# A change to a kernel

A Trainium2 kernel in Tile. Each change is traced through the code before it is run; then its result is given, and at the end why.

## The inputs

The reference program's inputs, by name, type and shape:

~~~text
x: float32 [1, 48, 48, 768]
L0_conv_qkv_w: float32 [768, 2304]
L0_conv_qkv_b: float32 [2304]
L0_conv_proj_w: float32 [768, 768]
L0_conv_proj_b: float32 [768]
L0_conv_rel_pos_h: float32 [95, 64]
L0_conv_rel_pos_w: float32 [95, 64]
L0_conv_ln1_g: float32 [768]
L0_conv_ln1_b: float32 [768]
L0_conv_ln2_g: float32 [768]
L0_conv_ln2_b: float32 [768]
L0_conv_mlp_w1: float32 [768, 3072]
L0_conv_mlp_b1: float32 [3072]
L0_conv_mlp_w2: float32 [3072, 768]
L0_conv_mlp_b2: float32 [768]
L1_conv_w1: float32 [2, 8, 96, 96]
L1_conv_b1: float32 [2, 8, 96]
L1_conv_w2: float32 [2, 8, 96, 96]
L1_conv_b2: float32 [2, 8, 96]
~~~

## The kernel

This version passes the check below. Parts that the changes do not touch are left out, as marked.

~~~python
from contextlib import ExitStack
from functools import partial
import concourse.bass as bass
import concourse.tile as tile
from concourse import mybir
from concourse.bass import ds, ts
from concourse._compat import with_exitstack
F32 = mybir.dt.float32
F32R = mybir.dt.float32r
I32 = mybir.dt.int32
AF = mybir.ActivationFunctionType
ALU = mybir.AluOpType
AX = mybir.AxisListType
PSUM = bass.MemoryType.PSUM
DRAM = bass.MemoryType.DRAM
P = 128
HW = 48
T = HW * HW
NT = T // P
C = 768
NC = C // P
HD = 64
SG = 768
FF = 4 * C
FCH = 256
TB = 768
G = 384
NB = 8
BS = C // NB
CH = C // 2
KW = HW // 2 + 1
LAM = 0.01
LOW = -3.0e38
BIG = 1.0e15
V_LN1G, V_LN1B, V_LN2G, V_LN2B, V_QB, V_KB, V_VB, V_B1 = 0, 6, 12, 18, 24, 30, 36, 42
V_N = V_B1 + FF // P
# ... lines 37 to 62 left out
):
    nc = tc.nc
    def balanced_copy(i, dst, src):
        if i % 2:
            nc.scalar.copy(dst, src)
        else:
            nc.vector.tensor_copy(dst, src)
    const = ctx.enter_context(tc.tile_pool(name="const", bufs=1))
    ident = const.tile([P, P], F32, name="ident")
    nc.sync.dma_start(out=ident, in_=c_ident)
    vec = const.tile([P, V_N], F32, name="vec")
    nc.sync.dma_start(out=vec, in_=vecs)
    eps = const.tile([P, 1], F32, name="eps")
    nc.vector.memset(eps, 1e-5)
    ones = const.tile([P, P], F32, name="ones")
    nc.vector.memset(ones, 1.0)
    def col(i):
        return vec[:, i : i + 1]
    dram = ctx.enter_context(tc.tile_pool(name="scratch", bufs=1, space=DRAM))
    z1 = [dram.tile([HW * 2 * KW, CH], F32, name=f"z1_{k}") for k in range(2)]
    z2 = [dram.tile([HW * 2 * KW, CH], F32, name=f"z2_{k}") for k in range(2)]
    q_d = [dram.tile([P, T], F32, name=f"q_d{i}") for i in range(NC)]
    k_d = [dram.tile([P, T], F32, name=f"k_d{i}") for i in range(NC)]
    v_d = dram.tile([T, C], F32, name="v_d")
    oT = dram.tile([C, T], F32, name="oT")
    big1 = ctx.enter_context(tc.tile_pool(name="big1", bufs=1))
    main = big1.tile([P, NT * C], F32, name="main")
    x1 = main.rearrange("p (t c) -> p t c", t=NT)
    shared = big1.tile([P, NC * TB + 9 * G], F32, name="shared")
    xt = shared[:, : NC * TB].rearrange("p (c t) -> p c t", c=NC)
    xs = shared[:, NC * TB :].rearrange("p (k c t) -> p k c t", k=3, c=3)
    def normalise(pool, src, hat=None, made=None):
        stats = pool.tile([P, 2, 6], F32, name="stats")
        for i in range(2):
            nc.vector.bn_stats(stats[:, i, :], src[:, ts(i, C // 2)])
        mv = pool.tile([P, 2], F32, name="mv")
        nc.vector.bn_aggr(mv, stats.rearrange("p a b -> p (a b)"))
        rstd = pool.tile([P, 1], F32, name="rstd")
        nc.scalar.activation(rstd, mv[:, 1:2], AF.Sqrt, bias=eps)
        nc.vector.reciprocal(rstd, rstd)
        if hat is None:
            hat = pool.tile([P, C], F32, name="hat", bufs=4)
        last = nc.vector.tensor_scalar(hat, src, mv[:, 0:1], rstd, ALU.subtract, ALU.mult)
        if made is not None:
            made.append(last)
        return hat
    def transposed(psum, hats, dst, g, gcol, bcol, tag):
        for c in range(NC):
            tp = psum.tile([P, G], F32, name="tp", tag=tag)
            for i, hat in enumerate(hats):
                nc.tensor.transpose(tp[:, ts(i, P)], hat[:, ts(c, P)], ident)
            if c % 2:
                nc.scalar.activation(
                    dst[:, c, ts(g, G)], tp, AF.Identity, bias=col(bcol + c), scale=col(gcol + c)
                )
            else:
                nc.vector.tensor_scalar(
                    dst[:, c, ts(g, G)], tp, col(gcol + c), col(bcol + c), ALU.mult, ALU.add
                )
    def left(eng, a11, a12, a21, a22, s):
        eng.tensor_tensor(s[0], a21, a22, ALU.add)
        eng.tensor_tensor(s[1], s[0], a11, ALU.subtract)
        eng.tensor_tensor(s[2], a12, s[1], ALU.subtract)
        eng.tensor_tensor(a21, a11, a21, ALU.subtract)
    def right(eng, b11, b12, b21, b22, t):
        eng.tensor_tensor(t[0], b12, b11, ALU.subtract)
        eng.tensor_tensor(t[1], b22, t[0], ALU.subtract)
        eng.tensor_tensor(t[2], b21, t[1], ALU.subtract)
        eng.tensor_tensor(b12, b22, b12, ALU.subtract)
    def sums_of_tokens(xt, xs, piece=None):
        b11, b12, b21, b22 = (xt[:, ds(3 * i, 3), ts(j, G)] for i in range(2) for j in range(2))
        t1, t2, t4 = (xs[:, i] for i in range(3))
        steps = ((t1, b12, b11), (t2, b22, t1), (t4, b21, t2), (b12, b22, b12))
        for i, (dst, a, b) in enumerate(steps):
            if piece is None or piece == min(i, 2):
                nc.vector.tensor_tensor(dst, a, b, ALU.subtract)
    def parts_of_tokens(xt, xs, at=slice(None)):
        blocks = [xt[:, ds(3 * i, 3), ts(j, G)] for i, j in ((0, 0), (1, 0), (0, 1), (1, 1))]
        return [a[:, :, at] for a in (*blocks, *(xs[:, i] for i in range(3)))]
    blocks = x.rearrange("(a h b w) c -> a b h w c", h=8, b=3, w=16)
    def by_rows(a):
        return a.rearrange("p (h b w) -> p b h w", h=8, b=3, w=16)
    def by_blocks(a):
        return a.rearrange("p (b h w) -> p b h w", h=8, b=3, w=16)
    with ExitStack() as flag_scope:
        flag_pool = flag_scope.enter_context(tc.tile_pool(name="flag", bufs=1))
        sums = flag_pool.tile([P, NC * (T // G)], F32, name="sums")
        inverse = flag_pool.tile([P, G], F32, name="inverse")
        nc.vector.memset(inverse, 0.0)
        col_parts = flag_pool.tile([P, 2 * T], F32, name="col_parts")
        col_hi, col_lo = (col_parts[:, ts(i, T)].bitcast(F32R) for i in range(2))
        pw = col_parts.rearrange("p (c f) -> p c f", c=NC)
        with ExitStack() as att:
            cst = att.enter_context(tc.tile_pool(name="att_const", bufs=1))
            relT = cst.tile([P, 2, 2, 112], F32, name="relT")
            select = cst.tile([P, 2, P], F32R, name="select")
            r_pool = att.enter_context(tc.tile_pool(name="att_r", bufs=2))
            b_pool = att.enter_context(tc.tile_pool(name="att_b", bufs=3))
            banks = []
            def small_banks(psum, n):
                banks[:] = [psum.tile([P, G], F32, name=f"small{i}") for i in range(n)]
                for bank in banks:
                    nc.vector.memset(bank, 0.0)
            def small_bank():
                banks.append(banks.pop(0))
                return banks[-1]
            copies = [0]
            def two_parts(hi, lo, src):
                both = shared[:, ds(3 * T + (copies[0] % 2) * G, G)]
                copies[0] += 1
                dims = {f"x{i}": k for i, k in enumerate(src.shape[1:])}
                names = " ".join(dims)
                both = both.rearrange(f"p ({names}) -> p {names}", **dims)
                nc.scalar.copy(both, src)
                nc.scalar.copy(hi, src)
                nc.vector.tensor_tensor(lo, both, hi.bitcast(F32), ALU.subtract)
            heads = {}
            def fetch_values(pr):
                nc.sync.dma_start(
                    out=heads[pr][2], in_=v_d[:, ts(pr, P)].rearrange("(k p) f -> p k f", p=P)
                )
            def fetch(pr, pool=None):
                if pool is None:
                    three = [shared[:, ts(i, T)] for i in range(3)]
                else:
                    three = [pool.tile([P, T], F32, name=name) for name in ("qT", "kT", "v")]
                qT, kT, v = three
                nc.sync.dma_start(out=qT, in_=q_d[pr])
                nc.sync.dma_start(out=kT, in_=k_d[pr])
                heads[pr] = qT, kT, v.rearrange("p (k f) -> p k f", k=NT)
            def columns(pr, i):
                qT = heads[pr][0].rearrange("p (c b h w) -> p b w c h", c=6, b=3, h=8)
                ps = small_bank().rearrange("p (w c h) -> p w c h", w=8, h=8)
                for r in range(8):
                    w = 8 * i + r
                    for j in range(2):
                        nc.tensor.matmul(
                            ps[ds(64 * j, HW), r], relT[:, j, 1, 47 - w : 95 - w],
                            qT[:, w // 16, w % 16], start=True, stop=True,
                        )
                hi, lo = (
# ... lines 204 to 210 left out
            def relative(pr, c):
# ... lines 212 to 221 left out
                row_hi = r_pool.tile([P, G], F32R, name="row_hi")
                row_lo = r_pool.tile([P, G], F32R, name="row_lo")
                two_parts(row_hi, row_lo, hp)
                terms = b_pool.tile([P, 3, 3, G], F32R, name="terms")
# ... lines 226 to 239 left out
            def constants():
                nc.vector.memset(relT, 0.0)
                for j in range(2):
                    nc.sync.dma_start(out=relT[ts(j, 64), j], in_=rel)
                nc.vector.tensor_scalar(relT, relT, HD**0.5, None, ALU.mult)
                raw = shared[:, ds(3 * T + 2 * G, 2 * P)].rearrange("p (a k) -> p a k", a=2)
                for j in range(2):
                    nc.sync.dma_start(out=raw[ts(j, 64)], in_=c_select)
                nc.vector.tensor_copy(select, raw)
            def queries_keys_values(qkv):
                size = 0
                def view(*shape):
                    nonlocal size
                    n = 1
                    for k in shape:
                        n *= k
                    size += n
                    a = main[:, ds(size - n, n)]
                    if len(shape) == 2:
                        return a.rearrange("p (a b) -> p a b", b=shape[1])
                    return a.rearrange("p (a b c) -> p a b c", b=shape[1], c=shape[2])
                xt, xs = view(NC, TB), view(3, 3, G)
                pairs = [(view(NC, 2, P), view(3, 3, P)) for _ in range(2)]
                wpool = qkv.enter_context(tc.tile_pool(name="qkv_w", bufs=1))
                stage = qkv.enter_context(tc.tile_pool(name="qkv_out", bufs=7))
                upool = qkv.enter_context(tc.tile_pool(name="qkv_u", bufs=2))
                ln1 = qkv.enter_context(tc.tile_pool(name="ln1", bufs=3))
                psum = qkv.enter_context(tc.tile_pool(name="ps_qkv", bufs=1, space=PSUM))
                small_banks(qkv.enter_context(tc.tile_pool(name="ps_q", bufs=1, space=PSUM)), 2)
                wv = wpool.tile([P, NC, C], F32, name="wv")
                wvs = wpool.tile([P, 3, 3, CH], F32, name="wvs")
                def weights_of_values(k):
                    nc.sync.dma_start(
                        out=wv[:, :, ts(k, CH)],
                        in_=qkv_w[:, ds(2 * C + k * CH, CH)].rearrange("(c p) f -> p c f", p=P),
                    )
                    if k == 0:
                        return
                    left(
                        nc.gpsimd, wv[:, 0:3, :CH], wv[:, 3:6, :CH], wv[:, 0:3, CH:], wv[:, 3:6, CH:],
                        [wvs[:, i] for i in range(3)],
                    )
                def weights_of(pr, slot, behind=None):
                    w, ws = pairs[slot]
                    for i in range(2):
# ... lines 285 to 288 left out
                        if behind is not None:
                            tc.add_manual_dep(
# ... lines 291 to 302 left out
                def arrive(g):
                    x3 = b_pool.tile([P, 3, C], F32, name="x3", tag="terms")
                    for i in range(3):
                        nc.sync.dma_start(out=x3[:, i], in_=blocks[g, i])
                    arrived[g] = x3
                normalised = []
                def normal(t):
                    x3 = arrived[t // 3]
                    normalise(ln1, x3[:, t % 3], x3[:, t % 3], normalised)
                def channels_first(g):
                    x3 = arrived[g]
                    for c0 in range(0, NC, 2):
                        tp = [psum.tile([P, G], F32, name=f"m{c0 % 4 + j}") for j in range(2)]
# ... lines 316 to 328 left out
                def seven(product):
                    bank = [psum.tile([P, G], F32, name=f"m{i}") for i in range(4)]
                    def made(i, k, first):
                        product(bank[i], k, first)
                        return bank[i]
                    m1 = upool.tile([P, G], F32, name="m1")
                    nc.scalar.copy(m1, made(0, 1, True))
                    u = upool.tile([P, G], F32, name="u")
                    nc.vector.tensor_tensor(u, made(1, 6, True), m1, ALU.add)
                    u7 = upool.tile([P, G], F32, name="u7")
# ... lines 339 to 343 left out
                def queries_and_keys(p, pr, w, ws):
# ... lines 345 to 351 left out
                    def product(bank, k, first):
                        a, b = pairs_of[k]
                        for c in range(3):
                            nc.tensor.matmul(
                                bank, a[:, c, :], b[:, c, :], start=(first and c == 0),
                                stop=(c == 2), skip_group_check=not first,
                            )
                    for i, j, bank, other in seven(product):
                        bias = col((V_QB, V_KB)[i - 1] + pr)
                        o = stage.tile([P, G], F32, name="o")
# ... lines 362 to 368 left out
                def values(p, i):
# ... lines 370 to 378 left out
                    def product(bank, k, first):
                        a, b = pairs_of[k]
                        for c in range(3):
                            nc.tensor.matmul(
                                bank, a[:, c, :], b[:, c, :], start=(first and c == 0),
                                stop=(c == 2), skip_group_check=not first,
                            )
                    for k, j, bank, other in seven(product):
                        o = stage.tile([P, G], F32, name="o")
# ... lines 388 to 437 left out
            with tc.manual_schedule(engines={mybir.EngineType.PE, mybir.EngineType.SP}):
                with ExitStack() as qkv:
                    queries_keys_values(qkv)
                psum = att.enter_context(tc.tile_pool(name="ps_att", bufs=1, space=PSUM))
                small_banks(psum, 1)
                kv_b = att.enter_context(tc.tile_pool(name="att_kv_b", bufs=1))
                o_pool = att.enter_context(tc.tile_pool(name="att_o", bufs=2))
                kv = [None, kv_b]
                exps = main.rearrange("p (n j q) -> p n j q", n=18, j=2)
                RUN = 9
                def scores(pr, c, kt, p):
                    qT, kT = heads[pr][:2]
                    a, b = divmod(kt, 3)
                    sp = psum.tile([P, 2, 512], F32, name="sp", bufs=3)
# ... lines 452 to 464 left out
                def products(op, v, kt0, ps, first):
                    for i in range(first, first + 3):
                        for j in range(2):
                            nc.tensor.matmul(
                                op[ts(j, 64)], v[:, kt0 + i, ts(j, 64)], ps[i][:, j, :],
                                start=(kt0 + i == 0), stop=(kt0 + i == NT - 1),
                            )
                def set_aside(op):
                    ot = o_pool.tile([P, G], F32, name="ot")
                    nc.scalar.copy(ot, op)
                    return ot
                def finish(pr, c, acc, ot):
# ... lines 477 to 482 left out
                    rden = o_pool.tile([P, G], F32, name="rden", bufs=1)
# ... lines 484 to 490 left out
                    o = o_pool.tile([P, G], F32, name="o")
# ... lines 492 to 496 left out
                for n, (pr, c, u) in enumerate(runs):
# ... lines 498 to 503 left out
                    if u == 0:
                        acc = o_pool.tile([P, 2, G], F32, name="acc")
# ... lines 506 to 535 left out
                    if u == 0:
                        op = psum.tile([P, G], F32, name="op")
# ... lines 538 to 543 left out
        ln2 = flag_scope.enter_context(tc.tile_pool(name="ln2", bufs=4))
        for i in range(4):
            ln2.tile([P, C], F32, name="hat")
        pj = flag_scope.enter_context(tc.tile_pool(name="proj", bufs=6))
        def residual(t):
            nc.sync.dma_start(out=x1[:, t, :], in_=x[ts(t, P), :])
            nc.gpsimd.tensor_tensor(x1[:, t, :], x1[:, t, :], pb, ALU.add)
        def outputs(t, og=None):
            if og is None:
                og = pj.tile([P, NC, P], F32, name="og")
            nc.sync.dma_start(out=og, in_=oT[:, ts(t, P)].rearrange("(c p) t -> p c t", p=P))
            return og
        def projected(psum, t, og):
            for k in range(2):
                pp = psum.tile([P, CH], F32, name="pp", tag="o")
                for c in range(NC):
                    nc.tensor.matmul(
                        pp, og[:, c, :], pw[:, c, ts(k, CH)], start=(c == 0), stop=(c == NC - 1)
                    )
                half = x1[:, t, ts(k, CH)]
                nc.vector.tensor_tensor(half, pp, half, ALU.add)
        EARLY = NT // 2
        with tc.tile_pool(name="ps_flag", bufs=1, space=PSUM) as psum, tc.tile_pool(
            name="ps_early", bufs=2, space=PSUM
        ) as psum_early, tc.manual_schedule(engines={mybir.EngineType.PE}):
            early = {t: outputs(t) for t in range(3)}
            pb = pj.tile([P, C], F32, name="pb", bufs=1)
            nc.sync.dma_start(out=pb, in_=proj_b[0, :].partition_broadcast(P))
            b2 = pj.tile([P, C], F32, name="b2_early", bufs=1)
# ... lines 573 to 575 left out
            total = flag_pool.tile([P, 2], F32, name="total")
            nc.vector.tensor_reduce(total[:, 0:1], sums, AX.X, ALU.add)
            nc.vector.tensor_reduce(total[:, 1:2], inverse, AX.X, ALU.add)
            within = flag_pool.tile([P, 2], F32, name="within")
            nc.vector.tensor_scalar(within, total, BIG, None, ALU.is_lt)
            both = flag_pool.tile([P, 1], F32, name="both")
            nc.vector.tensor_tensor(both, within[:, 0:1], within[:, 1:2], ALU.mult)
            for t in range(1, EARLY):
                if t == 2:
                    line = psum.tile([1, P], F32, name="line")
                    nc.tensor.transpose(line, both, ident)
                    all_f = flag_pool.tile([1, 1], F32, name="all_f")
                    nc.vector.tensor_reduce(all_f, line, AX.X, ALU.min)
                    all_i = flag_pool.tile([1, 1], I32, name="all_i")
# ... lines 590 to 596 left out
        with tc.If(safe < 1):
            with ExitStack() as att:
                xnT = main.rearrange("p (c t) -> p c t", c=NC)
                with tc.tile_pool(name="g_ln1", bufs=3) as ln1, tc.tile_pool(
                    name="g_ps_ln1", bufs=2, space=PSUM
                ) as psum:
                    for g in range(T // G):
                        hats = []
                        for i in range(3):
                            xi = ln1.tile([P, C], F32, name="g_xt")
# ... lines 607 to 609 left out
                psum = att.enter_context(tc.tile_pool(name="ps_gen", bufs=2, space=PSUM))
                cst = att.enter_context(tc.tile_pool(name="gen_const", bufs=1))
                w_pool = att.enter_context(tc.tile_pool(name="gen_w", bufs=1))
                q_pool = att.enter_context(tc.tile_pool(name="gen_q", bufs=1))
                p_pool = att.enter_context(tc.tile_pool(name="gen_p", bufs=2))
                s_pool = att.enter_context(tc.tile_pool(name="gen_s", bufs=2))
                relT = cst.tile([HD, 2, 112], F32, name="g_relT")
                nc.sync.dma_start(out=relT, in_=rel)
                kb = cst.tile([P, NC], F32, name="g_kb")
# ... lines 619 to 622 left out
                for pr in range(NC):
                    w3 = []
                    for n, name in enumerate(("g_wq", "g_wk", "g_wv")):
                        w = w_pool.tile([P, NC, P], F32, name=name)
# ... lines 627 to 632 left out
                    vb = w_pool.tile([P, P], F32, name="g_vb")
                    nc.sync.dma_start(out=vb, in_=v_b[0, ts(pr, P)].partition_broadcast(P))
                    for g in range(T // G):
                        kp = psum.tile([P, G], F32, name="g_kp", tag="m")
# ... lines 637 to 649 left out
                    for g in range(T // G):
                        vp = psum.tile([P, 3, P], F32, name="g_vp", tag="m")
# ... lines 652 to 660 left out
                    for sg in range(T // SG):
                        q_aug = [
                            q_pool.tile([112, SG], F32, name=f"q_aug{j}", tag=f"q_aug{j}", bufs=2)
                            for j in range(2)
                        ]
                        for i in range(2):
                            qp = psum.tile([P, G], F32, name="qp", tag="m")
# ... lines 668 to 672 left out
                            nc.scalar.activation(
                                q_aug[0][0:64, ts(i, G)], qp[0:64, :], AF.Identity,
                                bias=vec[0:64, V_QB + pr : V_QB + pr + 1],
                            )
                            nc.vector.tensor_scalar(
                                q_aug[1][0:64, ts(i, G)], qp[64:128, :],
                                vec[64:128, V_QB + pr : V_QB + pr + 1], None, ALU.add,
                            )
                        for i in range(2):
                            hp = psum.tile([P, G], F32, name="g_hp", tag="m")
                            for r in range(8):
                                h = sg * 16 + i * 8 + r
                                for j in range(2):
                                    nc.tensor.matmul(
                                        hp[ts(j, 64), ts(r, HW)],
                                        relT[:, 0, 47 - h : 111 - h],
                                        q_aug[j][0:64, ds((i * 8 + r) * HW, HW)],
                                        start=True, stop=True,
                                    )
                            nc.scalar.copy(q_aug[0][64:112, ts(i, G)], hp[0:48, :])
                            nc.vector.tensor_copy(q_aug[1][64:112, ts(i, G)], hp[64:112, :])
                        rwT = q_pool.tile([P, SG], F32, name="rwT")
                        q_by_w = [q.rearrange("p (h w) -> p w h", w=HW) for q in q_aug]
                        rwT_by_w = rwT.rearrange("p (h w) -> p w h", w=HW)
                        for i in range(2):
                            wp = psum.tile([P, 24, 16], F32, name="g_wp", tag="m")
                            for r in range(24):
                                w = i * 24 + r
                                for j in range(2):
                                    nc.tensor.matmul(
                                        wp[ts(j, 64), r, :],
                                        relT[:, 1, 47 - w : 111 - w],
                                        q_by_w[j][0:64, w, :],
                                        start=True, stop=True,
                                    )
                            balanced_copy(i, rwT_by_w[:, ts(i, 24), :], wp)
                        rw = q_pool.tile([P, SG // P, P], F32, name="rw")
                        for i in range(2):
                            rp = psum.tile([P, 3, P], F32, name="g_rp", tag="m")
                            for k in range(3):
                                nc.tensor.transpose(rp[:, k, :], rwT[:, ts(3 * i + k, P)], ident)
                            balanced_copy(i, rw[:, ts(i, 3), :], rp)
                        for j in range(2):
                            for qt in range(SG // P):
                                s = p_pool.tile([P, T], F32, name="s")
                                mx = s_pool.tile([P, T // G], F32, name="mx")
# ... lines 719 to 721 left out
                                for g in range(T // G):
                                    sp = psum.tile([P, G], F32, name="g_sp", tag="s")
                                    nc.tensor.matmul(
                                        sp, q_aug[j][:, ts(qt, P)], k_aug[j][:, ts(g, G)],
                                        start=True, stop=True,
                                    )
                                    nc.vector.tensor_tensor_reduce(
                                        s[:, ts(g, G)].rearrange("p (a b) -> p a b", b=HW),
                                        sp.rearrange("p (a b) -> p a b", b=HW),
                                        by_col, 1.0, LOW, ALU.add, ALU.max, mx[:, g : g + 1],
                                    )
                                nmx = s_pool.tile([P, 1], F32, name="nmx")
                                nc.vector.tensor_reduce(nmx, mx, AX.X, ALU.max, negate=True)
                                den = s_pool.tile([P, 1], F32, name="g_den")
                                nc.scalar.activation(s, s, AF.Exp, bias=nmx, accum_out=den)
                                rden = s_pool.tile([P, 1], F32, name="rden")
                                nc.vector.reciprocal(rden, den)
                                diag = s_pool.tile([P, P], F32, name="diag")
                                nc.gpsimd.tensor_scalar(diag, ident, rden, None, ALU.mult)
                                op = psum.tile([P, P], F32, name="g_op", tag="o")
                                for kg in range(NT // 3):
                                    tp = psum.tile([P, 3, P], F32, name="tpp", tag="t")
                                    for i in range(3):
                                        nc.tensor.transpose(tp[:, i, :], s[:, ts(3 * kg + i, P)], ident)
                                    pT = s_pool.tile([P, 3, P], F32, name="pT", bufs=4)
                                    balanced_copy(kg, pT, tp)
                                    for i in range(3):
                                        kt = 3 * kg + i
# ... lines 750 to 753 left out
                                bp = psum.tile([P, P], F32, name="bp", tag="m")
                                nc.tensor.matmul(bp, ones, diag, start=True, stop=True)
                                rows = slice(64 * j, 64 * j + 64)
                                bc = s_pool.tile([P, P], F32, name="bc")
                                nc.scalar.copy(bc[rows, :], bp[rows, :])
                                ot = s_pool.tile([P, P], F32, name="ot_g")
                                nc.vector.tensor_tensor(ot[rows, :], op[rows, :], bc[rows, :], ALU.mult)
                                nc.sync.dma_start(
                                    out=oT[ds(pr * P + 64 * j, 64), ds(sg * SG + qt * P, P)],
                                    in_=ot[rows, :],
                                )
            with tc.tile_pool(name="g_ps_proj", bufs=2, space=PSUM) as psum:
# ... lines 766 to 771 left out
        with tc.tile_pool(name="ps_proj", bufs=2, space=PSUM) as psum:
            hats = []
            for t in range(EARLY, NT):
                projected(psum, t, later[t] if t in later else outputs(t))
                n = t - EARLY
                if n < 6:
                    hats.append(normalise(ln2, x1[:, n, :]))
                    nc.gpsimd.tensor_tensor(x1[:, n, :], x1[:, n, :], b2, ALU.add)
                if n in (2, 5):
                    transposed(psum, hats, xt, n // 3, V_LN2G, V_LN2B, tag="t")
                    hats = []
                if n == 5:
                    sums_of_tokens(xt, xs)
    turn = ctx.enter_context(tc.tile_pool(name="turn", bufs=6))
    first_loads = []
    def load_frequencies(half, k0):
        rows = z1[half].rearrange("(r k) c -> r k c", k=KW)
        tiles = []
        for k in range(k0, min(k0 + 4, KW), 2):
            n = min(2, KW - k)
            zi = turn.tile([P, C], F32, name="zi", tag="turn")
            zi = zi[: 2 * HW].rearrange("p (k c) -> p k c", c=CH)
            nc.sync.dma_start(out=zi[:, :n], in_=rows[:, k : k + n, :])
            tiles.append(zi)
        return tiles
    with ExitStack() as mlp:
        bias = mlp.enter_context(tc.tile_pool(name="mlp_const", bufs=1))
        b2 = bias.tile([P, C], F32, name="b2")
        nc.sync.dma_start(out=b2, in_=mlp_b2[0, :].partition_broadcast(P))
        rows_dft = bias.tile([P, 6, 2 * 2 * KW], F32, name="rows_dft")
        nc.sync.dma_start(out=rows_dft, in_=c_rows)
        psum = mlp.enter_context(tc.tile_pool(name="ps_mlp", bufs=1, space=PSUM))
        hpool = mlp.enter_context(tc.tile_pool(name="mlp_h", bufs=2))
        upool = mlp.enter_context(tc.tile_pool(name="mlp_u", bufs=2))
        wpool = mlp.enter_context(tc.tile_pool(name="mlp_w", bufs=2))
        n_f = FF // FCH
        kept = {}
        def hidden(p, n):
            w = wpool.tile([P, NC, FCH], F32, name="w1")
# ... lines 811 to 813 left out
            ws = wpool.tile([P, 3, 3, P], F32, name="w1s")
            a11, a12, a21, a22 = (w[:, ds(3 * j, 3), ts(i, P)] for i in range(2) for j in range(2))
            left(nc.gpsimd, a11, a12, a21, a22, [ws[:, i] for i in range(3)])
            v = wpool.tile([P, 2, C], F32, name="w2")
# ... lines 818 to 820 left out
            vs = wpool.tile([P, 3, CH], F32, name="w2s")
            right(
                nc.gpsimd, v[:, 0, :CH], v[:, 0, CH:], v[:, 1, :CH], v[:, 1, CH:],
                [vs[:, i] for i in range(3)],
            )
            h = hpool.tile([P, 2, TB], F32, name="hT")
            hs = hpool.tile([P, 3, G], F32, name="hs", bufs=1)
            kept[p, n] = h, hs, v, vs
            bank = [psum.tile([P, G], F32, name=f"h{i}") for i in range(4)]
            def product(i, a, b, start):
                for c in range(3):
                    nc.tensor.matmul(
                        bank[i], a[:, c, :], b[:, c, :],
                        start=(start and c == 0), stop=(c == 2), skip_group_check=not start,
                    )
            def gelu(i, k, src):
                nc.scalar.activation(
                    h[:, i, ts(k, G)], src, AF.Gelu, bias=col(V_B1 + 2 * n + i)
                )
            def summed(src, other, name, bufs=2):
                t = upool.tile([P, G], F32, name=name, bufs=bufs)
                nc.vector.tensor_tensor(t, src, other, ALU.add)
                return t
            b11, b21, t3, b22, t1, t2, t4 = parts_of_tokens(xt, xs)
            s1, s2, s4 = (ws[:, i] for i in range(3))
            product(0, a11, b11, True)
            m1 = upool.tile([P, G], F32, name="m1")
            nc.scalar.copy(m1, bank[0])
            product(1, s2, t2, True)
            u = summed(bank[1], m1, "u")
            yield
            product(2, a21, t3, True)
            u7 = summed(bank[2], u, "u7")
            product(3, s1, t1, True)
            gelu(1, 1, summed(bank[3], u7, "c", 3))
            yield
# ... lines 857 to 868 left out
        def added(p, n, i):
            h, hs, v, vs = kept[p, n]
            bank = [psum.tile([P, CH], F32, name=f"o{k}") for k in range(4)]
            if n == 0:
                acc[i] = upool.tile([P, CH], F32, name=f"acc{i}", bufs=1)
# ... lines 874 to 876 left out
            s1, s2, s4 = (hs[:, k, ts(i, P)] for k in range(3))
            b11, t3, b21, b22 = (v[:, f, ts(k, CH)] for f in range(2) for k in range(2))
            t1, t2, t4 = (vs[:, k] for k in range(3))
            t = 2 * (p * 3) + i
            x11, x12, x21, x22 = (
                x1[:, t + 3 * j, ts(k, CH)] for j in range(2) for k in range(2)
            )
            def product(k, a, b, start, *into):
                nc.tensor.matmul(bank[k], a, b, start=start, stop=True, skip_group_check=not start)
                for dst in into:
                    nc.vector.tensor_tensor(dst, bank[k], dst, ALU.add)
            nc.tensor.matmul(bank[0], a11, b11, start=True, stop=True)
            if n == 0:
                nc.vector.tensor_copy(acc[i], bank[0])
            else:
                nc.vector.tensor_tensor(acc[i], bank[0], acc[i], ALU.add)
            product(1, s2, t2, True, acc[i])
            product(2, s3, t3, True, x22)
            product(3, s1, t1, True, x22)
            product(0, a12, b21, False, x11)
            product(2, a22, t4, False, x21)
            product(3, s4, b22, False, x12)
            if n == n_f - 1:
                nc.vector.tensor_tensor(x21, x21, acc[i], ALU.add)
                nc.gpsimd.tensor_tensor(x12, x12, acc[i], ALU.add)
                nc.gpsimd.tensor_tensor(x22, x22, acc[i], ALU.add)
        def rows_forward(p):
            for k in range(2):
                for g in (2 * p, 2 * p + 1):
                    for a, parts in enumerate(((0,), (1, 2), (3, 4), (5,))):
                        zp = psum.tile([2 * 2 * KW, CH], F32, name="zp", tag=f"o{a}")
                        for b in parts:
                            nc.tensor.matmul(
                                zp, rows_dft[:, b, :], x1[:, 3 * g + b // 2, ts(k, CH)],
                                start=(b == parts[0]), stop=(b == parts[-1]),
                            )
                        zt = turn.tile([2 * 2 * KW, CH], F32, name="zt", bufs=8)
                        if p < 2:
                            nc.scalar.copy(zt, zp)
                        else:
                            balanced_copy(a, zt, zp)
                        nc.sync.dma_start(out=z1[k][ts(4 * g + a, 4 * KW), :], in_=zt)
                if (p, k) == (2, 0):
                    first_loads.extend(load_frequencies(0, k0) for k0 in (0, 4))
        hats = {}
        def normalised(p, i):
            t = 6 * p + i
            hats[i] = turn.tile([P, C], F32, name="hat2", tag="turn")
            normalise(upool, x1[:, t, :], hats[i])
            nc.gpsimd.tensor_tensor(x1[:, t, :], x1[:, t, :], b2, ALU.add)
        def turned(piece):
            for i in range(4 * piece, 4 * piece + 4):
                j, c = divmod(i, NC)
                tp = psum.tile([P, G], F32, name="tp2", tag=f"h{i % 4}")
                for k in range(3):
                    nc.tensor.transpose(tp[:, ts(k, P)], hats[3 * j + k][:, ts(c, P)], ident)
                nc.scalar.activation(
                    xt[:, c, ts(j, G)], tp, AF.Identity, bias=col(V_LN2B + c), scale=col(V_LN2G + c)
                )
        with tc.manual_schedule(engines={mybir.EngineType.PE}):
# ... lines 937 to 952 left out
    with ExitStack() as sp:
        psum = sp.enter_context(tc.tile_pool(name="ps_spec", bufs=2, space=PSUM))
        cst = sp.enter_context(tc.tile_pool(name="spec_const", bufs=1))
        zin = sp.enter_context(tc.tile_pool(name="spec_in", bufs=2))
        mid = sp.enter_context(tc.tile_pool(name="spec_mid", bufs=2))
        size = 0
        def view(rows, *shape):
            nonlocal size
            n = 1
            for k in shape:
                n *= k
            size += n
            names = "abc"[: len(shape)]
            dims = dict(zip(names, shape))
            return shared[:rows, ds(size - n, n)].rearrange(
                f"p ({' '.join(names)}) -> p {' '.join(names)}", **dims
            )
# ... lines 970 to 972 left out
        a1n = view(BS, NB, BS)
        irows = view(4 * KW, 6, P)
        icols = view(2 * HW, 2 * HW)
        cols = view(2 * HW, 2 * HW)
        d1 = cst.tile([BS, 2, NB], F32, name="d1")
# ... lines 978 to 986 left out
        nc.sync.dma_start(out=icols, in_=c_icols)
        nc.sync.dma_start(out=irows, in_=c_irows)
        nc.vector.tensor_scalar(a1n, a1[:, 1], -1.0, None, ALU.mult)
        z2_h = [z.rearrange("(r k) c -> r k c", k=KW) for z in z2]
        NBH = NB // 2
        def by_k(a):
            return a.rearrange("p (k h) -> p k h", h=HW)
        class Unit:
            def __init__(self, half, k0):
                self.half, self.k0 = half, k0
                self.nk = min(4, KW - k0)
                self.n = self.nk * HW
                self.zz = []
            def load(self):
                self.zi = first_loads.pop(0) if first_loads else load_frequencies(self.half, self.k0)
            def columns(self, i):
                if i == 0:
                    self.xf = mid.tile([BS, NBH, 2, 4, HW], F32, name="xf")
                if i >= self.nk:
                    return
                fp = psum.tile([BS, NBH, 2, HW], F32, name="fp", tag="f")
                for b in range(NBH):
                    nc.tensor.matmul(
                        fp[:, b].rearrange("p t h -> p (t h)"), self.zi[i // 2][:, i % 2, ts(b, BS)], cols,
                        start=True, stop=True,
                    )
                balanced_copy(i, self.xf[:, :, :, i, :], fp)
            def first(self, i):
                if i == 0:
                    self.o1 = mid.tile([BS, NBH, 4, 3, HW], F32, name="o1")
                b = NBH * self.half + i
                re, im = (
                    self.xf[:, i, t, : self.nk, :].rearrange("p k h -> p (k h)") for t in range(2)
                )
                lp = psum.tile([BS, 2, 4 * HW], F32, name="lp", tag="l")
                for t, (wr, wi) in enumerate(
                    ((a1[:, 0, b], a1n[:, b]), (a1[:, 1, b], a1[:, 0, b]))
                ):
                    nc.tensor.matmul(lp[:, t, : self.n], wr, re, start=True, stop=False)
                    nc.tensor.matmul(lp[:, t, : self.n], wi, im, start=False, stop=True)
                nc.vector.tensor_scalar(
                    self.o1[:, i, : self.nk, 1], by_k(lp[:, 0, : self.n]), d1[:, 0, b : b + 1], 0.0,
                    ALU.add, ALU.max,
                )
                nc.scalar.activation(
                    self.o1[:, i, : self.nk, 2], by_k(lp[:, 1, : self.n]), AF.Relu,
                    bias=d1[:, 1, b : b + 1],
                )
                nc.gpsimd.tensor_scalar(
                    self.o1[:, i, : self.nk, 0], self.o1[:, i, : self.nk, 2], -1.0, None, ALU.mult
                )
            def second(self, i):
                if i >= self.nk:
                    return
                zz = mid.tile([2 * HW, NBH, BS], F32, name="zz", bufs=10)
                self.zz.append(zz)
                blocks_at = NBH * self.half
                mp = psum.tile([2 * HW, NBH, BS], F32, name="mp2", tag="m")
                for e in range(NBH):
                    for t in range(2):
# ... lines 1047 to 1049 left out
                        )
                nc.vector.tensor_tensor(zz, mp, d2[:, ds(blocks_at, NBH)], ALU.add)
                flat = zz.rearrange("p n o -> p (n o)")
                cl = mid.tile([2 * HW, CH], F32, name="cl", bufs=3)
                nc.vector.tensor_scalar(cl, flat, LAM, -LAM, ALU.min, ALU.max)
                nc.gpsimd.tensor_tensor(flat, flat, cl, ALU.subtract)
            def back(self, i):
# ... lines 1057 to 1059 left out
                if i % 2 == 0:
                    self.y = mid.tile([2 * HW, 2, CH], F32, name="y", bufs=3)
                yp = psum.tile([2 * HW, CH], F32, name="yp", tag="y")
                nc.tensor.matmul(
                    yp, icols, zz.rearrange("p n o -> p (n o)"), start=True, stop=True
                )
                balanced_copy(i, self.y[:, i % 2, :], yp)
                if i % 2 or i == self.nk - 1:
                    n = i % 2 + 1
                    nc.sync.dma_start(
                        out=z2_h[self.half][:, ds(self.k0 + i + 1 - n, n), :], in_=self.y[:, :n]
                    )
        def rows_back(half, g):
            zo = zin.tile([4 * KW, 4, CH], F32, name="zo", bufs=3)
            nc.sync.dma_start(
                out=zo, in_=z2[half][ts(g, 16 * KW), :].rearrange("(a p) c -> p a c", a=4)
            )
            yield
            for i in range(3):
                yt = mid.tile([P, CH], F32, name="yt", bufs=4)
                rp = psum.tile([P, CH], F32, name="rps", tag="f")
                for e in range(2):
                    nc.tensor.matmul(
                        rp, irows[:, 2 * i + e, :], zo[:, i + e, :], start=(e == 0), stop=(e == 1)
                    )
                nc.vector.tensor_tensor(yt, rp, x1[:, 3 * g + i, ts(half, CH)], ALU.add)
                nc.sync.dma_start(out=out[ts(3 * g + i, P), ts(half, CH)], in_=yt)
                yield
        units = [Unit(half, k0) for half in range(2) for k0 in range(0, KW, 4)]
        ends = [[rows_back(half, g) for g in range(T // G)] for half in range(2)]
        def pieces(gens):
            for gen in gens:
                yield from gen
        with tc.manual_schedule(engines={mybir.EngineType.PE}):
            first_half = pieces(ends[0])
            for r in range(len(units) + 3):
                if r < len(units):
                    units[r].load()
                for i in range(4):
                    for stage, lag in (("back", 3), ("second", 2), ("first", 1), ("columns", 0)):
                        if 0 <= r - lag < len(units):
                            getattr(units[r - lag], stage)(i)
                    if r > len(units) // 2 + 4:
                        next(first_half, None)
            for _ in first_half:
# ... lines 1105 to 1107 left out
def _constants():
    import numpy as np
    n = HW
    k = np.arange(n)
    ang = 2 * np.pi * ((k[:, None] * k[None, :]) % n) / n
    cos, sin = np.cos(ang) / np.sqrt(n), np.sin(ang) / np.sqrt(n)
    onehot = np.repeat(np.eye(n), n, axis=1)
    select = np.zeros((64, 2, 8, 16))
    for part in range(2):
        for upper in range(2):
            for h in range(8):
                select[16 * part + 8 * upper + h, upper, h, :] = 1.0
        for w in range(16):
            select[32 + 16 * part + w, :, :, w] = 1.0
    fr = np.stack([cos[:, :KW], -sin[:, :KW]], 1).reshape(n, 2 * KW)
    twice = np.full((KW, 1), 2.0)
    twice[[0, KW - 1]] = 1.0
    si = sin[:KW] * twice
    si[[0, KW - 1]] = 0.0
    ir = np.concatenate([cos[:KW] * twice, -si], 0)
    fwd = np.zeros((8 * n, 8 * 2 * KW))
    inv = np.zeros((8 * 2 * KW, 8 * n))
    for r in range(8):
        fwd[r * n : (r + 1) * n, r * 2 * KW : (r + 1) * 2 * KW] = fr
        inv[r * 2 * KW : (r + 1) * 2 * KW, r * n : (r + 1) * n] = ir
    rows = np.zeros((P, 6, 4 * KW))
    irows = np.zeros((4 * KW, 6, P))
    for b in range(6):
        t, a = b // 2, (b + 1) // 2
        rows[:, b] = fwd[t * P : (t + 1) * P, a * 4 * KW : (a + 1) * 4 * KW]
        irows[:, b] = inv[a * 4 * KW : (a + 1) * 4 * KW, t * P : (t + 1) * P]
    cols = np.zeros((n, 2, 2, n))
    cols[:, 0, 0], cols[:, 0, 1] = cos, -sin
    cols[:, 1, 0], cols[:, 1, 1] = sin, cos
    icols = np.zeros((2, n, n, 2))
    icols[0, :, :, 0], icols[1, :, :, 0] = cos, -sin
    icols[0, :, :, 1], icols[1, :, :, 1] = sin, cos
    made = {
        "c_ident": np.eye(P),
        "c_onehot": onehot,
        "c_select": select.reshape(64, 2, P),
        "c_rows": rows,
        "c_cols": cols.reshape(2 * n, 2 * n),
        "c_icols": icols.reshape(2 * n, 2 * n),
        "c_irows": irows,
    }
    return {name: np.ascontiguousarray(a, np.float32) for name, a in made.items()}
def _laid_out(x, given):
    import numpy as np
    w = {name: np.asarray(a) for name, a in given.items()}
    def columns(v):
        return v.reshape(-1, P).T
    vecs = np.concatenate(
        [
            columns(v)
# ... lines 1163 to 1172 left out
    )
    rel = np.zeros((HD, 2, 112), np.float32)
    for i, name in enumerate(("L0_conv_rel_pos_h", "L0_conv_rel_pos_w")):
        rel[:, i, : 2 * HW - 1] = w[name][::-1].T
    arrays = {
        "x": np.asarray(x).reshape(T, C),
        "qkv_w": w["L0_conv_qkv_w"],
        "proj_w": w["L0_conv_proj_w"],
# ... lines 1181 to 1189 left out
        "fw2": w["L1_conv_w2"].transpose(2, 1, 0, 3),
        "fb2": w["L1_conv_b2"].reshape(2, -1),
    }
    return {name: np.ascontiguousarray(a) for name, a in arrays.items()}
def kernel(x, **given):
    import concourse.bacc as _bacc
# ... lines 1196 to 1200 left out
    for name, a in {**_laid_out(x, given), **_constants()}.items():
        arrays[f"in_{name}_dram"] = a
        args.append(
            nc.dram_tensor(
# ... lines 1205 to 1207 left out
    args.append(nc.dram_tensor("out_0_dram", (T, C), F32, kind="ExternalOutput").ap())
    with _tile.TileContext(nc) as tc:
        block_then_afno(tc, *args)
    r = _run(nc, [arrays], core_ids=[0])
    return r.results[0]["out_0_dram"].reshape(1, HW, HW, C)
~~~

## The check

Each version is built for the chip and then run in the instruction-level simulator with its race detector on. The run must end, and the outputs must be finite and agree with the reference within bounds. A version can fail by a data race, a semaphore race, a deadlock, NaN or inf, wrong values, a read of memory that it has not written, or a refusal by the build. The simulator fills memory that was never written with NaN and refuses most reads of bytes that still belong to an earlier tile. Tile gives a tile its slot at its first write; tiles of one tag take their slots in the order in which the code first writes them, while other ready work may be reordered; a deadlock over slots is found when the kernel is built.

## Change 1, to the kernel above

~~~diff
--- before.py
+++ after.py
@@ -79,7 +79,7 @@
     def col(i):
         return vec[:, i : i + 1]
     dram = ctx.enter_context(tc.tile_pool(name="scratch", bufs=1, space=DRAM))
-    z1 = [dram.tile([HW * 2 * KW, CH], F32, name=f"z1_{k}") for k in range(2)]
+    z1 = [dram.tile([HW * 64, CH], F32, name=f"z1_{k}") for k in range(2)]
     z2 = [dram.tile([HW * 2 * KW, CH], F32, name=f"z2_{k}") for k in range(2)]
     q_d = [dram.tile([P, T], F32, name=f"q_d{i}") for i in range(NC)]
     k_d = [dram.tile([P, T], F32, name=f"k_d{i}") for i in range(NC)]
@@ -785,7 +785,7 @@
     turn = ctx.enter_context(tc.tile_pool(name="turn", bufs=6))
     first_loads = []
     def load_frequencies(half, k0):
-        rows = z1[half].rearrange("(r k) c -> r k c", k=KW)
+        rows = z1[half].rearrange("(r k) c -> r k c", k=32)
         tiles = []
         for k in range(k0, min(k0 + 4, KW), 2):
             n = min(2, KW - k)
@@ -798,7 +798,7 @@
         bias = mlp.enter_context(tc.tile_pool(name="mlp_const", bufs=1))
         b2 = bias.tile([P, C], F32, name="b2")
         nc.sync.dma_start(out=b2, in_=mlp_b2[0, :].partition_broadcast(P))
-        rows_dft = bias.tile([P, 6, 2 * 2 * KW], F32, name="rows_dft")
+        rows_dft = bias.tile([P, 3, 8, 64], F32, name="rows_dft")
         nc.sync.dma_start(out=rows_dft, in_=c_rows)
         psum = mlp.enter_context(tc.tile_pool(name="ps_mlp", bufs=1, space=PSUM))
         hpool = mlp.enter_context(tc.tile_pool(name="mlp_h", bufs=2))
@@ -903,19 +903,25 @@
         def rows_forward(p):
             for k in range(2):
                 for g in (2 * p, 2 * p + 1):
-                    for a, parts in enumerate(((0,), (1, 2), (3, 4), (5,))):
-                        zp = psum.tile([2 * 2 * KW, CH], F32, name="zp", tag=f"o{a}")
-                        for b in parts:
+                    zp = []
+                    for pair in (((0, 0), (0, 1)), ((0, 2), (1, 3)), ((1, 2), (1, 5)),
+                                 ((1, 4), (2, 5)), ((2, 6), (2, 7))):
+                        for i, r in pair:
+                            if r // 2 == len(zp):
+                                zp.append(psum.tile([P, CH], F32, name="zp", tag=f"o{len(zp)}"))
                             nc.tensor.matmul(
-                                zp, rows_dft[:, b, :], x1[:, 3 * g + b // 2, ts(k, CH)],
-                                start=(b == parts[0]), stop=(b == parts[-1]),
+                                zp[r // 2][ts(r % 2, 64)], rows_dft[:, i, r],
+                                x1[:, 3 * g + i, ts(k, CH)],
+                                start=((i, r) not in ((1, 2), (2, 5))),
+                                stop=((i, r) not in ((0, 2), (1, 5))), skip_group_check=True,
                             )
-                        zt = turn.tile([2 * 2 * KW, CH], F32, name="zt", bufs=8)
+                    for a in range(4):
+                        zt = turn.tile([P, CH], F32, name="zt", bufs=8)
                         if p < 2:
-                            nc.scalar.copy(zt, zp)
+                            nc.scalar.copy(zt, zp[a])
                         else:
-                            balanced_copy(a, zt, zp)
-                        nc.sync.dma_start(out=z1[k][ts(4 * g + a, 4 * KW), :], in_=zt)
+                            balanced_copy(a, zt, zp[a])
+                        nc.sync.dma_start(out=z1[k][ts(4 * g + a, P), :], in_=zt)
                 if (p, k) == (2, 0):
                     first_loads.extend(load_frequencies(0, k0) for k0 in (0, 4))
         hats = {}
@@ -1075,14 +1081,24 @@
                 out=zo, in_=z2[half][ts(g, 16 * KW), :].rearrange("(a p) c -> p a c", a=4)
             )
             yield
-            for i in range(3):
+            rp = []
+            for a, pair in enumerate(
+                (((0, 0), (0, 1)), ((1, 0), (0, 1)), ((2, 0), (1, 1)), ((2, 0), (2, 1)))
+            ):
+                if a < 3:
+                    rp.append(psum.tile([P, CH], F32, name="rps", tag="fml"[a]))
+                for i, j in pair:
+                    shared_half = (i, j) in ((0, 1), (2, 0))
+                    nc.tensor.matmul(
+                        rp[i][ts(j, 64)], irows[:, a + i, ts(j, 64)], zo[:, a, :],
+                        start=(not shared_half or a % 2 == 0),
+                        stop=(not shared_half or a % 2 == 1), skip_group_check=shared_half,
+                    )
+                if a == 0:
+                    continue
+                i = a - 1
                 yt = mid.tile([P, CH], F32, name="yt", bufs=4)
-                rp = psum.tile([P, CH], F32, name="rps", tag="f")
-                for e in range(2):
-                    nc.tensor.matmul(
-                        rp, irows[:, 2 * i + e, :], zo[:, i + e, :], start=(e == 0), stop=(e == 1)
-                    )
-                nc.vector.tensor_tensor(yt, rp, x1[:, 3 * g + i, ts(half, CH)], ALU.add)
+                nc.vector.tensor_tensor(yt, rp[i], x1[:, 3 * g + i, ts(half, CH)], ALU.add)
                 nc.sync.dma_start(out=out[ts(3 * g + i, P), ts(half, CH)], in_=yt)
                 yield
         units = [Unit(half, k0) for half in range(2) for k0 in range(0, KW, 4)]
@@ -1119,22 +1135,22 @@
                 select[16 * part + 8 * upper + h, upper, h, :] = 1.0
         for w in range(16):
             select[32 + 16 * part + w, :, :, w] = 1.0
-    fr = np.stack([cos[:, :KW], -sin[:, :KW]], 1).reshape(n, 2 * KW)
+    fr = np.zeros((n, 2, 32))
+    fr[:, 0, :KW], fr[:, 1, :KW] = cos[:, :KW], -sin[:, :KW]
     twice = np.full((KW, 1), 2.0)
     twice[[0, KW - 1]] = 1.0
     si = sin[:KW] * twice
     si[[0, KW - 1]] = 0.0
     ir = np.concatenate([cos[:KW] * twice, -si], 0)
-    fwd = np.zeros((8 * n, 8 * 2 * KW))
+    fwd = np.zeros((8 * n, 8, 64))
     inv = np.zeros((8 * 2 * KW, 8 * n))
     for r in range(8):
-        fwd[r * n : (r + 1) * n, r * 2 * KW : (r + 1) * 2 * KW] = fr
+        fwd[r * n : (r + 1) * n, r] = fr.reshape(n, 64)
         inv[r * 2 * KW : (r + 1) * 2 * KW, r * n : (r + 1) * n] = ir
-    rows = np.zeros((P, 6, 4 * KW))
+    rows = fwd.reshape(3, P, 8, 64).transpose(1, 0, 2, 3)
     irows = np.zeros((4 * KW, 6, P))
     for b in range(6):
         t, a = b // 2, (b + 1) // 2
-        rows[:, b] = fwd[t * P : (t + 1) * P, a * 4 * KW : (a + 1) * 4 * KW]
         irows[:, b] = inv[a * 4 * KW : (a + 1) * 4 * KW, t * P : (t + 1) * P]
     cols = np.zeros((n, 2, 2, n))
     cols[:, 0, 0], cols[:, 0, 1] = cos, -sin
~~~

### Trace

1. Hunks in order.
- `z1` grows from 2400 to `HW * 64` = 3072 rows (DRAM).
- `load_frequencies` views `z1` with `k=32`.
- `rows_dft` becomes [128, 3, 8, 64].
- `rows_forward`: four `zp` tiles (tags o0 to o3), [128, 384], written in 64-partition halves with new start/stop flags; `zt` gets 128 partitions; the store uses `ts(4 * g + a, P)`.
- `rows_back`: three `rp` tiles on tags f, m, l, written in halves; `irows` index `a + i`.
- `_constants`: `fr` padded to 32 frequencies per part, `fwd` [384, 8, 64], `rows` by reshape.

2. Constants. `fwd[r*48:(r+1)*48, r] = fr.reshape(n, 64)` puts image row r's tokens on block r, with column part*32 + k; k = 25 to 31 are zero. `reshape(3, P, 8, 64).transpose(1, 0, 2, 3)` gives `rows[p, i, r] = fwd[i*128 + p, r]`, shape [128, 3, 8, 64], equal to the tile. The `dram_tensor` declaration for `c_rows` in `kernel` is partly left out.

3. Coverage of the forward pairs. Row r holds tokens 48r to 48r+47. Rows 0 and 1 (0–95) lie in tile 0. Row 2 (96–143) spans tiles 0 and 1. Rows 3 (144–191) and 4 (192–239) lie in tile 1. Row 5 (240–287) spans tiles 1 and 2. Rows 6 and 7 (288–383) lie in tile 2. The list holds (0,0), (0,1), (0,2), (1,3), (1,2), (1,5), (1,4), (2,5), (2,6), (2,7): ten pairs, exactly those.

4. Allocation. (0,0): r//2 = 0 = len, zp0. (0,2): 1 = len, zp1. (1,5): 2 = len, zp2. (2,6): 3 = len, zp3. No index runs ahead of the list.

5. Does a start clear an open group? The Trainium skill, "PSUM — Partial Sum Buffer", states that a first matmul clears the written-bits over its bank and only the 32-partition quadrants it writes, and that groups in different quadrants are independent.
- zp1: (0,2) starts partitions 0–63 with stop false. (1,3) starts 64–127, quadrants 2 and 3 only. (1,2) has start false and adds on 0–63, whose bits (0,2) set.
- zp2: (1,5) starts 64–127. (1,4) starts 0–63. (2,5) adds on 64–127.
Both split rows sum correctly. All these matmuls contract over 128 partitions from partition 0, so they are one row tile with different column tiles. The same page allows column tiles in one bank. 384 fp32 columns is 1536 bytes, inside one bank.

6. z1 layout. `zt` is copied from all 128 partitions of `zp[a]`, and both halves were written, the padding as products with zero columns. Store rows are (4g+a)*128 + (r%2)*64 + part*32 + k = h*64 + part*32 + k, with h = 8g + r. The last trip, g = 5, a = 3, writes rows 2944–3071, the end of 3072. The view with `k=32` gives 96 rows r' = 2h + part, the earlier ordering, matching `zi[: 2 * HW]`. The last load, k0 = 24, has n = 1 and reads k = 24. Every read row is written.

7. Slots in `ps_mlp`. With `bufs=1`, tags h0–h3 and o0–o3 stay eight banks. zp0 of the next g waits for the copy of zp0, and that copy needs only earlier matmuls and a `zt` slot, freed by stores. The `added` banks `o{k}` are released by vector adds traced earlier. No cycle forms.

8. SBUF. `rows_dft` goes from 600 to 1536 floats per partition: 2400 to 6144 bytes, +3744. `zt` stays 1536 bytes per slot. The MLP-phase sum in bytes per partition:
- const 512 + 288 + 32 + 512 = 1344
- main 55296; shared 8064*4 = 32256
- turn 6*3072 + 8*1536 = 30720
- bias 3072 + 6144 = 9216
- hpool 12288 + 4608 = 16896
- upool m1, u, u7 9216, c 4608, acc 3*1536 = 4608, small stats about 256: 18688
- wpool 2*(6144 + 4608 + 6144 + 4608) = 43008

The total is 207424. The Trainium skill, "SBUF — State Buffer", gives about 208 KiB (212992 bytes) usable, which leaves about 5500. Lines 857–868 of `hidden` are left out and may hold further tiles; three more 1536-byte slots would still fit, four would not.

9. Inverse blocks. `irows[:, b]` holds t = b//2, a = (b+1)//2. Chunk a of `zo` covers rows 2a and 2a+1, tokens 96a to 96a+95. Half (i, j) covers tokens 128i + 64j onward.
- a=0 (0–95): (0,0) and (0,1); b = 0 gives t=0, a=0.
- a=1 (96–191): (1,0) with b = 2 (t=1, a=1); (0,1) with b = 1 (t=0, a=1).
- a=2 (192–287): (2,0) with b = 4 (t=2, a=2); (1,1) with b = 3 (t=1, a=2).
- a=3 (288–383): (2,0) and (2,1), b = 5 (t=2, a=3).
Halves (0,1) = 64–127 and (2,0) = 256–319 need two chunks. The others need one. Indices agree.

10. Flags in `rows_back`. (0,1) starts at a=0 and adds at a=1 with stop; (0,0) comes before it on other quadrants. (2,0) starts at a=2 and adds at a=3, before (2,1) starts 64–127. rp1's halves are single groups. Reads follow `i = a - 1`: rp0 after a=1, rp1 after a=2, rp2 after a=3, each complete on 128 partitions. The operands are [100, 64] stationary and [100, 384] moving, with output starting at 0 or 64.

11. Slots in `ps_spec`, `bufs=2`, tags f, l, m, y: eight banks as before, and `rp` at 1536 bytes does not exceed `lp` (2*192*4 = 1536). The `yield`s let unit work run between steps, so tiles are held open. There are 14 units, and `next` runs once per i for r > 11.
- Step a=0,1: rp0 (f) is written and read; rp1 (m) is half written and held.
- Next i: `back` takes y, `second` takes the other m slot for `mp`, released by its own add into `zz`; `first` takes l, `columns` takes f.
- Step a=2: rp1 finishes and is read; rp2 (l) is held.
- Next i: one `lp` takes the other l slot, released by its vector and scalar reads; then a=3 closes rp2.
One allocation per tag falls between two `next` calls, so at most two tiles of a tag are live. Every slot wait points at a reader earlier in program order, so PE's fixed order does not deadlock. Yields per generator remain four, so the pacing against the `z2` stores is unchanged.

12. Group check. The non-shared halves of `rp` keep the check on while another half is open: (2,1) starts after (2,0) has stopped, (0,0) precedes (0,1), and (1,0) and (1,1) are closed groups. No `rp` matmul starts a checked group inside an open one in the same tile.

13. Weighing. No fault follows from the printed lines. The riskiest new access is the add of (1,2) onto zp1 after (1,3) started in the same bank, closed by `zp[r // 2][ts(r % 2, 64)]`, which keeps them on different quadrants. The remaining exposure is SBUF space, about 5 KiB spare with lines unseen. The forecast is a pass, with a build refusal the next most likely outcome.

Verdict before the run: it passes the check (chance of passing: 80 in 100).

### Result

The version passed the check. It also gave the right result on a Trainium2 chip.

## Why change 1 passed

A near version failed with a data race:

~~~text
PsumBankConflict: PSUM bank conflict (core 0): PE WRITE(zp_36815) and the earlier PE WRITE(zp_36815) both use PSUM bank 5, partitions 0-31, and nothing orders them: the earlier instruction is PE instruction #6582 and engine PE is only synchronized with PE instructions through #6578. PSUM collision: two Tensor Engine matmuls from different row tiles (stationary operands at SBUF partitions 64 and 0, tiling mode 64x128) write the same PSUM bank quadrant (partitions 0-99 and 0-99) without ordering. The PE array runs different row tiles of one tiling mode concurrently; on trn2 this is NRT error 1004 (PSUM_COLLISION) at 4 or more fp32 columns per matmul and silently wrong sums at 1-2 columns.
[cut]
~~~

From that version to this one (the hunks that bear on the fault; 5 others are left out):

~~~diff
--- before.py
+++ after.py
@@ -904,25 +904,23 @@
             for k in range(2):
                 for g in (2 * p, 2 * p + 1):
-                    zp = [
-                        psum.tile([2 * 2 * KW, CH], F32, name="zp", tag=f"o{a}") for a in range(4)
-                    ]
-                    for n, pair in enumerate(
-                        (((0, 0), (1, 1)), ((2, 1), (0, 0)), ((4, 2), (5, 3)), ((5, 3), (3, 2)))
-                    ):
-                        for j, (b, a) in enumerate(pair):
-                            at = ts(j, 64)
+                    zp = []
+                    for pair in (((0, 0), (0, 1)), ((0, 2), (1, 3)), ((1, 2), (1, 5)),
+                                 ((1, 4), (2, 5)), ((2, 6), (2, 7))):
+                        for i, r in pair:
+                            if r // 2 == len(zp):
+                                zp.append(psum.tile([P, CH], F32, name="zp", tag=f"o{len(zp)}"))
                             nc.tensor.matmul(
-                                zp[a], rows_dft[at, b, :], x1[at, 3 * g + b // 2, ts(k, CH)],
-                                start=(n % 2 == 0), stop=(n % 2 == 1),
+                                zp[r // 2][ts(r % 2, 64)], rows_dft[:, i, r],
+                                x1[:, 3 * g + i, ts(k, CH)],
+                                start=((i, r) not in ((1, 2), (2, 5))),
+                                stop=((i, r) not in ((0, 2), (1, 5))), skip_group_check=True,
                             )
-                        if n % 2 == 0:
-                            continue
-                        for a in (n - 1, n):
-                            zt = turn.tile([2 * 2 * KW, CH], F32, name="zt", bufs=8)
-                            if p < 2:
-                                nc.scalar.copy(zt, zp[a])
-                            else:
-                                balanced_copy(a, zt, zp[a])
-                            nc.sync.dma_start(out=z1[k][ts(4 * g + a, 4 * KW), :], in_=zt)
+                    for a in range(4):
+                        zt = turn.tile([P, CH], F32, name="zt", bufs=8)
+                        if p < 2:
+                            nc.scalar.copy(zt, zp[a])
+                        else:
+                            balanced_copy(a, zt, zp[a])
+                        nc.sync.dma_start(out=z1[k][ts(4 * g + a, P), :], in_=zt)
                 if (p, k) == (2, 0):
                     first_loads.extend(load_frequencies(0, k0) for k0 in (0, 4))
~~~

The riskiest place is `rows_forward`, where several matmuls write one `zp` bank back to back and no semaphore orders them. Every matmul there takes `rows_dft[:, i, r]` and `x1[:, 3 * g + i, ts(k, CH)]` over all 128 partitions, so all belong to one row tile. The bank is split on the output side by `zp[r // 2][ts(r % 2, 64)]`. The Trainium skill, "PSUM — Partial Sum Buffer", states that column tiles may share a bank on disjoint partitions, while different row tiles may not write one bank at once.

The near version split the contraction instead: `at = ts(j, 64)` with `rows_dft[at, b, :]`. `zp[0]` received (0, 0) from partitions 0–63 and later (0, 0) from partitions 64–127, both onto partitions 0–99. `zp[1]` received partitions 64–127 first, then 0–63. The message names this pattern: stationary operands at partitions 64 and 0, tiling mode 64x128. `zp[2]` and `zp[3]` were split the same way, and the message does not say which `zp` it caught. Message and skill page agree. The original kernel used full 128-partition operands, which protected it.

Sums stay right because a start clears written-bits only on its own quadrants: (1,3) leaves (0,2) open, and (1,4) leaves (1,5) open. The chip run gave the right result; no chip run of the near version is shown.

The trace in hindsight. Step 5 decided it: all `zp` matmuls are one row tile, and the starts clear other quadrants than the open groups. For `rp`, step 12 stands: at a=2, (1,1) starts with the check on while (2,0) is open, but on `rp[1]` against `rp[2]`, which its "same tile" wording covers. Step 8's spare room above its sum of 207424 depended on left-out lines of `hidden`, and step 2 on the left-out declaration in `kernel`; the pass settles both, and the SBUF space doubt with them.

To carry over. When a change packs several matmuls into one PSUM bank, check whether it slices the stationary operand's partitions (row tiles, which in one tiling mode and without ordering collide in one bank quadrant) or the output's partitions (column tiles, which may share a bank). Then check that each start clears only quadrants with no open group.
